# A change to a kernel

A Trainium2 kernel in raw Bass. Each change is traced through the code before it is run; then its result is given, and at the end why.

## The inputs

From the reference program:

~~~python
kernel_name = 'mk_sandwich_d4_jaxref_r8_18dee2'
~~~

The reference program's inputs, by name, type and shape:

~~~text
L0_attn_x: float32 [8, 256, 128]
L0_attn_qkv_w: float32 [128, 384]
L0_attn_qkv_b: float32 [384]
L0_attn_out_w: float32 [128, 128]
L0_attn_out_b: float32 [128]
L0_ffn_sg: float32 [352, 128]
L0_ffn_su: float32 [352, 128]
L0_ffn_sd: float32 [128, 352]
L0_ffn_rg: float32 [7, 352, 128]
L0_ffn_ru: float32 [7, 352, 128]
L0_ffn_rd: float32 [7, 128, 352]
L0_ffn_wr: float32 [7, 128]
L0_ffn_rb: float32 [7]
L1_attn_w_qkv: float32 [128, 384]
L1_attn_w_out: float32 [128, 128]
L1_attn_b_out: float32 [128]
L1_ffn_Wp1: float32 [128, 128]
L1_ffn_bp1: float32 [128]
L1_ffn_Wp2: float32 [128, 8]
L1_ffn_bp2: float32 [8]
L1_ffn_W1: float32 [8, 128, 256]
L1_ffn_b1: float32 [8, 256]
L1_ffn_W2: float32 [8, 256, 128]
L1_ffn_b2: float32 [8, 128]
L1_ffn_Wo: float32 [128, 128]
L1_ffn_bo: float32 [128]
L2_attn_Wq: float32 [128, 1024]
L2_attn_Wk: float32 [128, 256]
L2_attn_Wv: float32 [128, 256]
L2_attn_Wpost: float32 [1024, 128]
L2_ffn_Wp1: float32 [128, 128]
L2_ffn_bp1: float32 [128]
L2_ffn_Wp2: float32 [128, 8]
L2_ffn_bp2: float32 [8]
L2_ffn_W1: float32 [8, 128, 256]
L2_ffn_b1: float32 [8, 256]
L2_ffn_W2: float32 [8, 256, 128]
L2_ffn_b2: float32 [8, 128]
L2_ffn_Wo: float32 [128, 128]
L2_ffn_bo: float32 [128]
L3_attn_Wq: float32 [128, 128]
L3_attn_Wk: float32 [128, 128]
L3_attn_Wv: float32 [128, 128]
L3_attn_Wo: float32 [128, 128]
L3_ffn_centroid: float32 [8, 128]
L3_ffn_Wg: float32 [8, 128, 342]
L3_ffn_bg: float32 [8, 342]
L3_ffn_W1: float32 [8, 128, 342]
L3_ffn_b1: float32 [8, 342]
L3_ffn_W2: float32 [8, 342, 128]
L3_ffn_b2: float32 [8, 128]
~~~

## The kernel

This version passes the check below. Parts that the changes do not touch are left out, as marked.

~~~python
from contextlib import ExitStack
import numpy as np
import concourse.bass as bass
from concourse import mybir
F32 = mybir.dt.float32
F32R = mybir.dt.float32r
U32 = mybir.dt.uint32
I32 = mybir.dt.int32
BF16 = mybir.dt.bfloat16
ALU = mybir.AluOpType
ACT = mybir.ActivationFunctionType
AX = mybir.AxisListType.X
P = 128
SEQS = 8
SEQ = 256
T = SEQ // P
TILES = SEQS * T
NH = 16
NG = 4
HG = NH // NG
# ... lines 21 to 33 left out
class Signal:
# ... lines 35 to 38 left out
    def at(self, i, c, back=0):
# ... lines 40 to 101 left out
        self.ps = ctx.enter_context(nc.psum_tensor(f"{name}_banks", [P, 8, BANK], F32))
# ... lines 103 to 112 left out
class Norm:
# ... lines 114 to 123 left out
    def moments(self, nc, dve, chain, src):
        for j in range(self.n):
            last = nc.vector.bn_stats(self.stats[:, j, :], src(j))
        last.then_inc(chain.next(), 1)
        dve.wait_ge(chain.sem, chain.so_far())
        own_wait(dve, self.waited)
        for j in range(self.n):
            last = nc.vector.bn_aggr(self.mean_var[:, j, :], self.stats[:, j, :])
        last.then_inc(chain.next(), 1)
        dve.wait_ge(chain.sem, chain.so_far())
        nc.vector.tensor_scalar(self.var[:, :], self.mean_var[:, :, 1], EPS, None, ALU.add).then_inc(
            self.var_ready.sem, 1)
    def power(self, nc, pool, i, minus_half):
        pool.wait_ge(self.var_ready.sem, self.var_ready.at(i, 1))
# ... lines 138 to 142 left out
def add_normed(nc, dve, chain, norm, i, x, tile0, f):
    dve.wait_ge(norm.rstd_ready.sem, norm.rstd_ready.at(i, 1))
    for j in range(norm.n):
        last = norm.apply(nc, j, f[:, j, :], f[:, j, :])
    last.then_inc(chain.next(), 1)
    dve.wait_ge(chain.sem, chain.so_far())
    for j in range(norm.n):
        last = nc.vector.tensor_tensor(x[:, tile0 + j, :], x[:, tile0 + j, :], f[:, j, :], ALU.add)
# ... lines 151 to 158 left out
        eng.wait_ge(self.sem, self.n)
def attention8(nc, g, layer, key, prefetch=None, background=None):
    causal, rope = layer == 0, layer == 1
    HS = 3 if causal else 4
    S = 2 * HS
    SCALE = float(D8) ** -0.5
# ... lines 165 to 171 stand in the diff
        ps = st.ps
        at = columns(g.w[key], ATT8[layer])
        spread = st.sb("spread", [P, 16, P], F32R)
        if causal:
            masks = st.sb("masks", [P, 2, BANK], BF16)
            ident16 = st.sb("ident16", [P, P], BF16)
# ... lines 178 to 180 left out
        qk = st.sb("qk", [P, 2 * SEQ])
        rot = st.sb("rot", [P, 2 * SEQ])
        hi = st.sb("hi", [P, 2 * SEQ], F32R)
        lo = st.sb("lo", [P, 2 * SEQ], F32R)
        QT = [st.sb(f"QT{k}", [P, NG, SEQ], F32R) for k in range(3)]
        KT = [st.sb(f"KT{k}", [P, NG, SEQ], F32R) for k in range(3)]
        V = [st.sb(f"V{k}", [P, T, NH, COLS]) for k in range(4)]
        rowmax = [st.sb(f"rowmax{k}", [P, T, NH]) for k in range(2)]
        mrow = [st.sb(f"mrow{h}", [2 * NG, SEQ], F32R) for h in range(2)]
        probs = [st.sb(f"probs{h}", [P, HS, 2, BANK]) for h in range(2)]
        raw = st.sb("raw", [P, NG, SEQ])
        recip = st.sb("recip", [P, T, NH])
# ... lines 193 to 200 left out
        (in_var, in_rstd, y_ready, yT_ps, yT_ready, qk_ps, cos_ready, rot_ps, rot_ready, qk_ready, hi_ready, lo_ready, v_ps,
         v_ready, stack_ps, stack_ready) = (st.sem(n) for n in (
             "in_var", "in_rstd", "y_ready", "yT_ps", "yT_ready", "qk_ps", "cos_ready", "rot_ps", "rot_ready", "qk_ready",
             "hi_ready", "lo_ready", "v_ps", "v_ready", "stack_ps", "stack_ready"))
        (score_ps, rowmax_ready, max_ps, mrow_ready, sT_ps, exp_done, pv_done, raw_ready, picked, cx_ready, cxT_ps,
         cxT_ready, out_ps, f_ready, out_var, out_rstd, fn_ready, x_done) = (st.sem(n) for n in (
             "score_ps", "rowmax_ready", "max_ps", "mrow_ready", "sT_ps", "exp_done", "pv_done", "raw_ready", "picked",
             "cx_ready", "cxT_ps", "cxT_ready", "out_ps", "f_ready", "out_var", "out_rstd", "fn_ready", "x_done"))
        masked = st.sem("masked")
        mrow_placed = [st.sem(f"mrow_placed{h}") for h in range(2)]
        steps = Count(st.sem("dve_steps"))
        Q_HI, Q_LO, K_HI, K_LO = (4 * k for k in range(4))
        valid = range(SEQS)
        SLOTS = SEQS + 5
# ... lines 215 to 220 stand in the diff
            if causal:
                return i, h, {0: (0, 1), 1: (), 2: (2, 3)}[k]
            return i, h, (k,)
        @block.sync
        def _(sp):
            if prefetch:
                prefetch(sp)
            def place(i, h):
                sp.wait_ge(mrow_ready, 2 * i + h + 1)
                for jj in range(2):
                    r = 32 * (2 * pair(i, h) + jj) + ROWS
# ... lines 232 to 239 left out
        def _(pool):
            if causal:
# ... lines 242 to 245 left out
                v = probs[h][:, k, :, :].rearrange("p j (b q) -> p j b q", q=P if k == 2 else SEQ)[:, :, :, 0:P]
                n = v.shape[2]
                nc.gpsimd.affine_select(v, v, [[0, 2], [0, n], [1, P]], ALU.is_ge, zero, base=0,
                                        channel_multiplier=-1).then_inc(masked, 1)
            def step(s, u):
# ... lines 251 to 274 stand in the diff
                                            ALU.add).then_inc(x_done, 1)
            for s in range(SLOTS):
                for u in range(S):
                    step(s, u)
            pool.wait_ge(x_done, SEQS)
        @block.vector
        def _(dve):
            for k in range(4):
                nc.vector.memset(V[k][:, :, :, DV:COLS], 0.0)
                nc.vector.memset(V[k][:, :, :, D8:DV], 1.0).then_inc(constants, 1)
            dve.wait_ge(g.loaded["shared"], 48)
            if causal:
# ... lines 287 to 290 left out
            def moments(k, i, src, done):
                for j in range(T):
                    last = nc.vector.bn_stats(stats[k][:, i, j, :], src(j))
                steps.after(last)
                steps.wait(dve)
                own_wait(dve, st.dve_waited)
                for j in range(T):
                    last = nc.vector.bn_aggr(mv[k][:, i, j, :], stats[k][:, i, j, :])
                steps.after(last)
                steps.wait(dve)
                nc.vector.tensor_scalar(var[k][:, i, :], mv[k][:, i, :, 1], EPS, None, ALU.add).then_inc(done, 1)
            def maxima(i, u):
                h, k = u // HS, u % HS
                j = 2 * pair(i, h)
                dve.wait_ge(score_ps, S * i + u + 1)
                if u == 0 and i >= 2:
                    dve.wait_ge(max_ps, 2 * i - 2)
                rm = rowmax[i % 2].rearrange("p t (j b) -> p t j b", b=HG)
                if causal and k == 0:
                    o, src = rm[:, 0, j:j + 2, :], ps[:, 2:4, :].rearrange("p j (b k) -> p j b k", b=HG)
                else:
# ... lines 312 to 339 stand in the diff
                        dve.wait_ge(constants, 4)
                    if ip >= 4:
                        dve.wait_ge(pv_done, 4 * (ip - 3))
                    vb = at["vb"].rearrange("p (o h d) -> p o h d", o=1, h=NH).to_broadcast([P, T, NH, D8])
                    nc.vector.tensor_tensor(V[ip % 4][:, :, :, 0:D8],
                                            ps[:, 0, 0:SEQ].rearrange("p (t h d) -> p t h d", t=T, h=NH), vb,
                                            ALU.add).then_inc(v_ready, 1)
# ... lines 347 to 353 stand in the diff
                    if i0 >= 2:
                        dve.wait_ge(yT_ps, i0 - 1)
                    for j in range(T):
                        last = nc.vector.tensor_scalar(y[i0 % 2][:, j, :], x[:, i0 * T + j, :], mv["in"][:, i0, j, 0:1],
                                                       rstd["in"][:, i0, j:j + 1], ALU.subtract, ALU.mult)
                    last.then_inc(y_ready, 1)
                if u == DF and i4 in valid:
                    dve.wait_ge(out_rstd, i4 + 1)
                    for j in range(T):
                        last = nc.vector.tensor_scalar(f[i4 % 2][:, j, :], f[i4 % 2][:, j, :], mv["out"][:, i4, j, 0:1],
                                                       rstd["out"][:, i4, j:j + 1], ALU.subtract, ALU.mult)
                    last.then_inc(fn_ready, 1)
                if u == MP and i3 in valid:
                    dve.wait_ge(picked, i3 + 1)
                    c = ps[:, 7, 0:T * NH * DV].rearrange("p (t h d) -> p t h d", t=T, h=NH)
                    steps.after(nc.vector.reciprocal(recip[:, :, :], c[:, :, :, D8]))
                    steps.wait(dve)
                    if i3 >= 1:
                        dve.wait_ge(cxT_ps, i3)
                    nc.vector.tensor_tensor(cx.rearrange("p t (h d) -> p t h d", h=NH), c[:, :, :, 0:D8],
                                            recip.rearrange("p t (h o) -> p t h o", o=1).to_broadcast([P, T, NH, D8]),
                                            ALU.mult).then_inc(cx_ready, 1)
                if u == S - 1 and i3 in valid:
                    dve.wait_ge(out_ps, i3 + 1)
                    if i3 >= 2:
                        dve.wait_ge(x_done, i3 - 1)
# ... lines 380 to 385 stand in the diff
        def stacks(u):
            return {3: (0,), 4: (1, 2), 5: (3,)}.get(u, ()) if causal else {5: (0, 1), 6: (2, 3)}.get(u, ())
        @block.scalar
        def _(act):
            nc.scalar.preload_act_table(ACT.Exp)
            def to_sbuf(i, h, jj):
                m = 4 * i + 2 * h + jj
                act.wait_ge(pv_done, m + 1)
                if i >= 1:
                    act.wait_ge(picked, i)
                nc.scalar.activation(raw[:, 2 * pair(i, h) + jj, :], ps[:, 6, 0:SEQ], ACT.Copy).then_inc(raw_ready, 1)
# ... lines 397 to 402 left out
            def stacked(i, n):
# ... lines 404 to 406 left out
                act.wait_ge(stack_ps, 4 * i + n + 1)
                bank = ps[:, 1 - n % 2, :].rearrange("p (g t) -> p g t", g=2)
                g2 = 2 * (n % 2)
                if n < 2:
                    nc.scalar.activation(QT[i % 3][:, g2:g2 + 2, :], bank, ACT.Copy).then_inc(stack_ready, 1)
# ... lines 412 to 417 stand in the diff
                    act.wait_ge(mrow_placed[h], 32 * i)
                nc.scalar.activation(mrow[h][:, :], ps[0:2 * NG, h, 0:SEQ], ACT.Copy,
                                     scale=-1.0).then_inc(mrow_ready, 1)
            def step(s, u):
                ip, i1, i2, i3 = s - 1, s - 2, s - 3, s - 4
# ... lines 423 to 428 left out
                if u == 0 and ip in valid:
# ... lines 430 to 433 left out
                    nc.scalar.activation(yT[:, :], ps[:, 0, 0:SEQ], ACT.Copy).then_inc(yT_ready, 1)
                if u == 0 and i2 in valid:
                    row(i2, 1)
                if u == MV and ip in valid and rope:
                    act.wait_ge(v_ps, ip + 1)
                    if ip == 0:
                        act.wait_ge(constants, 4)
                    if ip >= 4:
                        act.wait_ge(pv_done, 4 * (ip - 3))
                    nc.scalar.activation(V[ip % 4][:, :, :, 0:D8],
# ... lines 444 to 454 stand in the diff
                    for n in stacks(u):
                        stacked(ip, n)
                if u == MO and i3 in valid:
                    act.wait_ge(cxT_ps, i3 + 1)
                    if i3 >= 1:
                        act.wait_ge(out_ps, i3)
                    nc.scalar.activation(cxT[:, :], ps[:, 7, 0:SEQ], ACT.Copy).then_inc(cxT_ready, 1)
# ... lines 462 to 465 left out
        def _(pe):
# ... lines 467 to 470 left out
            def scores(i1, i2, u):
# ... lines 472 to 485 left out
                for b in range(4):
# ... lines 487 to 500 left out
                    if i1 in valid:
                        q, kk = QT[i1 % 3], KT[i1 % 3]
                        t, gp = (1, k - 1) if causal else (k // 2, k % 2)
                        for x_ in range(2):
# ... lines 505 to 509 left out
                            elif b < 2:
                                last = mm(ps[:, 2 + x_, b * SEQ:(b + 1) * SEQ], q[rows, 2 * gp + b, t * P:(t + 1) * P],
                                          kk[rows, 2 * gp + b, :], start=not causal, stop=(not causal) or b == 1)
                        if b == (3 if causal and k == 0 else 1):
                            last.then_inc(score_ps, 1)
            def values(i, h, unit):
                jj, kt = unit // 2, unit % 2
                j = 2 * pair(i, h) + jj
                m = 4 * i + 2 * h + jj
                if kt == 0:
                    if causal:
# ... lines 521 to 524 left out
                    if m:
                        pe.wait_ge(raw_ready, m)
                for b in range(HG):
                    o = ps[b * COLS:(b + 1) * COLS, 6, :]
                    v = V[i % 4][:, kt, HG * j + b, :]
                    if causal and kt == 1:
                        last = mm(o[:, P:SEQ], v, probs[h][:, 2, jj, b * P:(b + 1) * P], start=False, stop=True)
                    else:
                        last = mm(o[:, 0:SEQ], v, probs[h][:, b // 2 + (0 if causal else 2 * kt), jj, (b % 2) * SEQ:(b % 2 + 1) * SEQ],
# ... lines 534 to 539 stand in the diff
                for t in range(T):
                    last = nc.tensor.transpose(ps[0:2 * NG, h, t * P:(t + 1) * P], rowmax[i % 2][:, t, HG * j:HG * j + 2 * HG],
                                               g.ident[:, :])
                last.then_inc(max_ps, 1)
            def step(s, u):
                ip, i1, i2, i3 = s - 1, s - 2, s - 3, s - 4
# ... lines 546 to 560 left out
                if u == 1 and ip in valid:
# ... lines 562 to 564 left out
                    for k in range(2):
                        last = mm(ps[:, 1, k * SEQ:(k + 1) * SEQ], at["wqk"][:, k * P:(k + 1) * P], yT[:, :],
                                  start=True, stop=True)
                    last.then_inc(qk_ps, 1)
                    for t in range(T):
                        last = mm(ps[:, 0, t * P:(t + 1) * P], yT[:, t * P:(t + 1) * P], at["wv"], start=True, stop=True)
                    last.then_inc(v_ps, 1)
                if u == 2 and ip in valid and rope:
                    pe.wait_ge(cos_ready, ip + 1)
                    for k in range(2):
                        last = mm(ps[:, 1, k * SEQ:(k + 1) * SEQ], at["wrot"][:, k * P:(k + 1) * P], yT[:, :],
                                  start=True, stop=True)
                    last.then_inc(rot_ps, 1)
# ... lines 578 to 602 stand in the diff
                            blk = 2 * (n % 2) + gg
                            o = ps[:, 1 - n % 2, gg * SEQ:(gg + 1) * SEQ]
                            mm(o, spread[:, m_hi + blk, :], hi[:, kq * SEQ:(kq + 1) * SEQ], start=True, stop=False)
                            last = mm(o, spread[:, m_lo + blk, :], lo[:, kq * SEQ:(kq + 1) * SEQ], start=False, stop=True)
                        last.then_inc(stack_ps, 1)
                if u == MO and i3 in valid:
                    pe.wait_ge(cx_ready, i3 + 1)
# ... lines 610 to 612 left out
                if u == MN and i3 in valid:
                    pe.wait_ge(cxT_ready, i3 + 1)
                    for t in range(T):
                        last = mm(ps[:, 7, SEQ + t * P:SEQ + (t + 1) * P], cxT[:, t * P:(t + 1) * P], at["wo"],
# ... lines 617 to 646 left out
MOE = {
# ... lines 648 to 697 left out
def experts(nc, g, layer, key, w, mix=None, bias=None, out=None):
# ... lines 699 to 708 left out
    with ExitStack() as ctx:
        st = Stage(nc, ctx, f"m{layer}")
        ps = st.ps
        at = columns(g.w[key], MOE[layer])
# ... lines 713 to 765 left out
            bias_hi, bias_lo = (st.sb(f"bias_{k}", [BIAS_ROWS, BIAS // BIAS_ROWS], F32R) for k in ("hi", "lo"))
# ... lines 767 to 784 left out
        (t_ps, y_hi_ready, y_lo_ready, gu_ps, gate_ready, h_ready, hT_ps, hT_hi_ready, hT_lo_ready, down_ps, second_ready,
         result_ready, sum_ready, f_ready, out_var, out_rstd, shift_ready, fn_ready, x_done, pe_waited) = (
# ... lines 787 to 814 left out
        bank = 4 if by_distance else 7
# ... lines 816 to 825 left out
        def raw(e):
# ... lines 827 to 863 left out
        def _(pool):
# ... lines 865 to 896 left out
            for kind, r, *t in events:
# ... lines 898 to 914 left out
                if kind == "combine":
                    if not by_distance:
                        pool.wait_ge(parts_loaded[r], 32)
                        a = parts[r]
                        nc.gpsimd.tensor_tensor(a[:, 0, :, :], a[:, 0, :, :], a[:, 1, :, :], ALU.add).then_inc(sum_ready, 1)
# ... lines 920 to 923 left out
        def _(dve):
            dve.wait_ge(loaded, 16)
            nc.vector.tensor_scalar(region[:, :], at["iota"], float(TOKENS), None, ALU.mult).then_inc(region_ready, 1)
            if by_distance:
                nc.vector.memset(ones_f[:, :], 1.0)
                nc.vector.tensor_tensor(c2[:, 0:NE], at["router"], at["router"], ALU.mult).then_inc(c2_ready, 1)
                nc.vector.tensor_scalar(c2[:, 2 * NE:3 * NE], at["router"], -2.0, None, ALU.mult).then_inc(c2_ready, 1)
# ... lines 931 to 940 left out
            def tables():
# ... lines 942 to 948 left out
                if by_distance:
                    dve.wait_ge(bias_high, 1)
                    nc.vector.tensor_tensor(bias_lo[:, :], bias_raw[:, :], bias_hi[:, :].bitcast(F32),
                                            ALU.subtract).then_inc(bias_low, 1)
            def moments(k, r, src, done):
                for j in range(RT):
                    last = nc.vector.bn_stats(stats[k][:, r * RT + j, :], src(j))
                steps.after(last)
                steps.wait(dve)
                own_wait(dve, st.dve_waited)
                for j in range(RT):
                    last = nc.vector.bn_aggr(mv[k][:, r * RT + j, :], stats[k][:, r * RT + j, :])
                steps.after(last)
                steps.wait(dve)
                nc.vector.tensor_scalar(var[k][:, tiles(r)], mv[k][:, tiles(r), 1], EPS, None, ALU.add).then_inc(done, 1)
# ... lines 964 to 966 left out
            def split(e):
                n = split_at[e]
                r = rows_of[2]
                dve.wait_ge(hi_ready, n)
# ... lines 971 to 974 left out
                nc.vector.tensor_tensor(down[0:r, 2, 1, :], raw_rest, down[0:r, 2, 0, :].bitcast(F32),
                                        ALU.subtract).then_inc(split_ready, 1)
# ... lines 977 to 1044 left out
            def gaps(r):
# ... lines 1046 to 1052 left out
                nc.vector.tensor_tensor(gap[k][:, :], best[:, :, 1], best[:, :, 0], ALU.subtract).then_inc(gap_ready, 1)
# ... lines 1054 to 1065 left out
            def share(r):
# ... lines 1067 to 1077 left out
                else:
                    nc.vector.tensor_scalar(yrow[0][:, tiles(r), P + 1], th[k][:, :], -0.5, 0.5, ALU.mult, ALU.add)
                    nc.vector.tensor_scalar(yrow[1][:, tiles(r), P + 1], th[k][:, :], 0.5, 0.5, ALU.mult,
                                            ALU.add).then_inc(share_ready, 1)
# ... lines 1082 to 1123 left out
            def low_y(i):
# ... lines 1125 to 1127 left out
                nc.vector.tensor_tensor(y_lo[i % 3][:, :], ps[:, 4, 0:P], y_hi[i % 3][:, :].bitcast(F32),
                                        ALU.subtract).then_inc(y_lo_ready, 1)
# ... lines 1130 to 1140 left out
            def low_hT(i):
# ... lines 1142 to 1144 left out
                nc.vector.tensor_tensor(hT_lo[i % 2][:, :, :], ps[:, 5, 0:FC * P].rearrange("p (c t) -> p c t", c=FC),
                                        hT_hi[i % 2][:, :, :].bitcast(F32), ALU.subtract).then_inc(hT_lo_ready, 1)
            def results(i):
                kind, b = work[i]
                o = ps[:, 6, 0:2 * P]
                if kind == "shared":
                    dve.wait_ge(second_ready, i + 1)
                    nc.vector.tensor_tensor(shared[:, b, :], o[:, 0:P], shared[:, b, :], ALU.add).then_inc(result_ready, 1)
                    return
                dve.wait_ge(second_ready, i + 1)
                if by_distance:
                    if b >= RB:
                        dve.wait_ge(result_sent[b % RB], 16 * (b // RB))
                    nc.vector.scalar_tensor_tensor(result[b % RB][:, :], o[:, 0:P], yb[b % YB][:, P + 1:P + 2],
                                                   second[i % 2][:, :], ALU.mult, ALU.add).then_inc(result_ready, 1)
                else:
                    nc.vector.tensor_tensor(result[b % RB][:, :], o[:, 0:P], result[b % RB][:, :], ALU.add).then_inc(
                        result_ready, 1)
            def combine(r):
                a = parts[r]
                if by_distance:
                    dve.wait_ge(parts_loaded[r], 32)
                    nc.vector.tensor_tensor(a[:, 0, :, :], a[:, 0, :, :], a[:, 1, :, :], ALU.add).then_inc(f_ready, 1)
                else:
# ... lines 1169 to 1171 left out
                    nc.vector.tensor_tensor(a[:, 0, :, :], a[:, 0, :, :], shared[:, tiles(r), :], ALU.add).then_inc(f_ready, 1)
                dve.wait_ge(f_ready, r + 1)
                moments("out", r, lambda j: a[:, 0, j, :], out_var)
            def residual(r):
                dve.wait_ge(fn_ready, r + 1)
                nc.vector.tensor_tensor(x[:, tiles(r), :], x[:, tiles(r), :], parts[r][:, 1, :, :], ALU.add).then_inc(x_done, 1)
            for n, (kind, r, *_) in enumerate(events):
# ... lines 1179 to 1191 left out
                if kind == "c_res":
                    dve.wait_ge(c_f_ready, r + 1)
                    nc.vector.tensor_tensor(x[:, tiles(r), :], x[:, tiles(r), :],
                                            cf[:, :].rearrange("p (t d) -> p t d", t=RT), ALU.add).then_inc(c_x_done, 1)
# ... lines 1196 to 1233 left out
        def _(act):
            nc.scalar.preload_act_table(ACT.Exp if by_distance else ACT.Silu)
            def split(e):
# ... lines 1237 to 1242 left out
                nc.scalar.activation(down[0:r, 2, 0, :], raw_rest, ACT.Copy).then_inc(hi_ready, 1)
# ... lines 1244 to 1249 left out
            def high_y(i):
# ... lines 1251 to 1253 left out
                nc.scalar.activation(y_hi[i % 3][:, :], ps[:, 4, 0:P], ACT.Copy).then_inc(y_hi_ready, 1)
# ... lines 1255 to 1259 left out
            def high_hT(i):
# ... lines 1261 to 1263 left out
                nc.scalar.activation(hT_hi[i % 2][:, :, :], ps[:, 5, 0:FC * P].rearrange("p (c t) -> p c t", c=FC),
                                     ACT.Copy).then_inc(hT_hi_ready, 1)
            def results(i):
# ... lines 1267 to 1269 left out
                if kind == "shared":
                    nc.scalar.activation(shared[:, b, :], o, ACT.Copy).then_inc(second_ready, 1)
                elif by_distance:
                    if i >= 2:
                        act.wait_ge(result_ready, i - 1)
                    nc.scalar.activation(second[i % 2][:, :], o, ACT.Copy, scale=yb[b % YB][:, P + 1:P + 2]).then_inc(
                        second_ready, 1)
                else:
                    if b >= RB:
                        act.wait_ge(result_sent[b % RB], 16 * (b // RB))
                    nc.scalar.activation(result[b % RB][:, :], o, ACT.Copy).then_inc(second_ready, 1)
            if by_distance:
                act.wait_ge(bias_loaded, 16)
                nc.scalar.activation(bias_hi[:, :], bias_raw[:, :], ACT.Copy).then_inc(bias_high, 1)
            for kind, r, *_ in events:
                if kind == "c_norm":
# ... lines 1286 to 1288 left out
                    nc.scalar.activation(cyT[:, :], ps[:, 0, :], ACT.Copy).then_inc(c_yT_ready, 1)
                if kind == "c_proj":
                    act.wait_ge(c_qk_ps, r + 1)
                    nc.scalar.activation(cqk[r % 2][:, :, :].rearrange("p (b t) c -> p b (t c)", b=2), ps[:, 2:4, :],
                                         ACT.Copy).then_inc(c_qk_ready, 1)
# ... lines 1294 to 1296 left out
                    nc.scalar.activation(cvT[r % 2][:, :], ps[:, 1, :], ACT.Copy).then_inc(c_v_ready, 1)
# ... lines 1298 to 1305 left out
                if kind == "c_zn":
# ... lines 1307 to 1309 left out
                    nc.scalar.activation(ccT[:, :], ps[:, 5, :], ACT.Copy).then_inc(c_cx_ready, 1)
# ... lines 1311 to 1315 left out
                if kind == "norm":
# ... lines 1317 to 1319 left out
                    nc.scalar.activation(yT[r % 2][:, :], ps[:, 7, :], ACT.Copy).then_inc(yT_ready, 1)
                    act.wait_ge(y_ready, r + 1)
                    nc.scalar.activation(yrow[1][:, tiles(r), 0:P], yrow[0][:, tiles(r), 0:P], ACT.Copy).then_inc(copied, 1)
# ... lines 1323 to 1346 left out
        def _(pe):
# ... lines 1348 to 1367 left out
            def channel_scores(r):
# ... lines 1369 to 1373 left out
                qk = cqk[r % 2]
# ... lines 1375 to 1536 left out
SEL = [("nav_w", P), ("nav_b", 1), ("choose_w", NE), ("choose_b", NE), ("wo", P), ("bo", P)]
SEL_EXPERT = [("w1", F_SEL), ("w2", F_SEL), ("b1", F_SEL // P), ("b2", 1)]
def columns(tensor, names):
    at, off = {}, 0
    for name, width in names:
        at[name] = tensor[:, off:off + width]
# ... lines 1543 to 1545 left out
def selected_ffn(nc, g, layer, key, experts_dram, load_next=None):
    x = g.x
    with ExitStack() as ctx:
        st = Stage(nc, ctx, f"f{layer}")
        ps = st.ps
        wb = g.w[key]
        at = columns(wb, SEL)
# ... lines 1553 to 1598 left out
        def _(pool):
# ... lines 1600 to 1603 left out
            def with_bias(i):
                pool.wait_ge(y_ready, i + 1)
                if i >= 2:
                    pool.wait_ge(f_ready, i - 1)
                nc.gpsimd.tensor_tensor(yb[i % 2][:, :, :], y[i % 3][:, :, :],
                                        bo[:, :].rearrange("p (o d) -> p o d", o=1).to_broadcast([P, T, P]),
                                        ALU.add).then_inc(yb_ready, 1)
# ... lines 1611 to 1619 left out
            for s in range(SEQS + 3):
# ... lines 1621 to 1624 left out
                if s - 1 in ahead:
                    i = s - 1
                    pool.wait_ge(out_var, i + 1)
                    nc.gpsimd.tensor_tensor(rstd["out"][:, i, :], var["out"][:, i, :], g.minus_half[:, 0:T],
                                            ALU.pow).then_inc(out_rstd, 1)
                if s - 2 in ahead:
                    i = s - 2
                    pool.wait_ge(t_ready, i + 1)
                    nc.gpsimd.tensor_tensor(x[:, T * i:T * i + T, :], x[:, T * i:T * i + T, :], t[i % 2][:, :, :],
                                            ALU.add).then_inc(x_done, 1)
            pool.wait_ge(x_done, SEQS)
        @block.vector
        def _(dve):
            dve.wait_ge(loaded, 16)
            nc.vector.tensor_scalar(bo[:, :], at["bo"], 0.3, None, ALU.mult).then_inc(bo_ready, 1)
            def moments(k, i, src, done):
                for j in range(T):
                    last = nc.vector.bn_stats(stats[k][:, i, j, :], src(j))
                steps.after(last)
                steps.wait(dve)
                own_wait(dve, st.dve_waited)
                for j in range(T):
                    last = nc.vector.bn_aggr(mv[k][:, i, j, :], stats[k][:, i, j, :])
                steps.after(last)
                steps.wait(dve)
                nc.vector.tensor_scalar(var[k][:, i, :], mv[k][:, i, :, 1], EPS, None, ALU.add).then_inc(done, 1)
# ... lines 1651 to 1669 left out
            nc.vector.tensor_scalar(last_var[:, :], last_mv[:, 1:2], EPS, None, ALU.add).then_inc(last_var_ready, 1)
# ... lines 1671 to 1684 left out
            for s in range(SEQS + 3):
# ... lines 1686 to 1689 left out
                if s - 1 in ahead:
# ... lines 1691 to 1695 left out
                    nc.vector.scalar_tensor_tensor(f[i % 2][:, :, :], ps[:, 6 + i % 2, 0:SEQ].rearrange("p (t d) -> p t d", t=T),
                                                   0.3, yb[i % 2][:, :, :], ALU.mult, ALU.add).then_inc(f_ready, 1)
                    dve.wait_ge(f_ready, i + 1)
# ... lines 1699 to 1705 left out
        def _(act):
            nc.scalar.preload_act_table(ACT.Gelu)
            act.wait_ge(loaded, 16)
            def to_sbuf(i):
# ... lines 1710 to 1712 left out
                nc.scalar.activation(yT[i % 2][:, :], ps[:, i % 2, 0:SEQ], ACT.Copy).then_inc(yT_ready, 1)
            act.wait_ge(y_lastT_ps, 1)
            nc.scalar.activation(y_lastT[:, :], ps[:, 6, 0:SEQS], ACT.Copy).then_inc(y_lastT_ready, 1)
            to_sbuf(0)
            act.wait_ge(nav_ps, 1)
            nc.scalar.activation(nav[:, :], ps[:, 7, 0:SEQS], ACT.Gelu, bias=at["nav_b"]).then_inc(nav_ready, 1)
# ... lines 1719 to 1746 left out
        def _(pe):
# ... lines 1748 to 1760 left out
            mm(ps[:, 7, 0:SEQS], at["nav_w"], y_lastT[:, :], start=True, stop=True).then_inc(nav_ps, 1)
            pe.wait_ge(nav_ready, 1)
            mm(ps[0:SEQS, 6, 0:NE], nav[:, :], at["choose_w"], start=True, stop=True).then_inc(logit_ps, 1)
            for s in range(SEQS + 1):
# ... lines 1765 to 1773 left out
                if s - 1 in ahead:
                    i = s - 1
                    pe.wait_ge(r_ready, i + 1)
                    if i >= 2:
                        pe.wait_ge(f_ready, i - 1)
# ... lines 1779 to 1792 left out
GQA = [("wq", NH * D64), ("wk", NG * P), ("wv", NG * D64), ("wpost", NH * D64)]
def grouped_attention(nc, g, key):
# ... lines 1795 to 1797 left out
    S = PAIRS
    x = g.x
    with ExitStack() as ctx:
        st = Stage(nc, ctx, "a2")
        ps = st.ps
        at = columns(g.w[key], GQA)
# ... lines 1804 to 1806 left out
        Q = {part: [st.sb(f"q_{part}{k}", [P, PAIRS, SEQ], F32R) for k in range(3)] for part in ("hi", "lo")}
        K = {part: [st.sb(f"k_{part}{k}", [P, NG, SEQ], F32R) for k in range(3)] for part in ("hi", "lo")}
# ... lines 1809 to 1816 left out
        both = [st.sb(f"both{k}", [P, 2, SEQ]) for k in range(4)]
# ... lines 1818 to 1829 left out
        (score_ps, rowmax_ready, max_ps, mrow_ready, sT_ps, exp_done, pv_ps, craw_ready, sums_ps, recip_ready, recip_out, factor_ready,
         cx_ready, out_ps, f_ready, out_var, out_rstd, fn_ready, x_done) = (st.sem(n) for n in (
# ... lines 1832 to 1836 left out
        valid = range(SEQS)
# ... lines 1838 to 1843 left out
        def _(sp):
# ... lines 1845 to 1853 left out
            def spread(i):
# ... lines 1855 to 1857 left out
                sp.wait_ge(recip_out, 16 * HG * (i + 1))
# ... lines 1859 to 1873 left out
        def _(pool):
            nc.gpsimd.memset(maxima[:, :, :, :].bitcast(F32), 0.0).then_inc(maxima_clear, 1)
            def key_halves(i, u):
# ... lines 1877 to 1881 left out
                nc.gpsimd.tensor_tensor(both[u % 4][:, :, :], p[:, :, 0, :], p[:, :, 1, :], ALU.add).then_inc(both_ready, 1)
            def step(s, u):
                i0, i4 = s, s - 5
                if s - 3 in valid:
                    key_halves(s - 3, u)
                if u == 1 and i0 in valid:
                    pool.wait_ge(in_var, i0 + 1)
                    nc.gpsimd.tensor_tensor(rstd["in"][:, i0, :], var["in"][:, i0, :], g.minus_half[:, 0:T],
                                            ALU.pow).then_inc(in_rstd, 1)
                if u == 2 and i4 in valid:
                    pool.wait_ge(out_var, i4 + 1)
                    nc.gpsimd.tensor_tensor(rstd["out"][:, i4, :], var["out"][:, i4, :], g.minus_half[:, 0:T],
                                            ALU.pow).then_inc(out_rstd, 1)
                if u == 4 and i4 in valid:
                    pool.wait_ge(fn_ready, i4 + 1)
                    nc.gpsimd.tensor_tensor(x[:, T * i4:T * i4 + T, :], x[:, T * i4:T * i4 + T, :], f[i4 % 2][:, :, :],
                                            ALU.add).then_inc(x_done, 1)
# ... lines 1899 to 1903 left out
        def _(dve):
# ... lines 1905 to 1913 left out
            def moments(k, i, src, done):
                for j in range(T):
                    last = nc.vector.bn_stats(stats[k][:, i, j, :], src(j))
                steps.after(last)
                steps.wait(dve)
                own_wait(dve, st.dve_waited)
                for j in range(T):
                    last = nc.vector.bn_aggr(mv[k][:, i, j, :], stats[k][:, i, j, :])
                steps.after(last)
                steps.wait(dve)
                nc.vector.tensor_scalar(var[k][:, i, :], mv[k][:, i, :, 1], EPS, None, ALU.add).then_inc(done, 1)
            def low_q(i, n):
# ... lines 1926 to 1929 left out
                nc.vector.tensor_tensor(Q["lo"][i % 3][:, 2 * n:2 * n + 2, :], halves(BANK_Q[n]), o,
                                        ALU.subtract).then_inc(q_lo, 1)
            def low_k(i, n):
                dve.wait_ge(k_hi, 2 * i + n + 1)
                o = K["hi"][i % 3][:, 2 * n:2 * n + 2, :].bitcast(F32)
                nc.vector.tensor_tensor(K["lo"][i % 3][:, 2 * n:2 * n + 2, :], halves(BANK_K[n]), o,
                                        ALU.subtract).then_inc(k_lo, 1)
            def normalised(i, n):
                if n == 0:
                    dve.wait_ge(factor_ready, 16 * HG * (i + 1))
# ... lines 1940 to 1942 left out
            def finished(s, u):
                ip, i3, i4 = s - 1, s - 4, s - 5
# ... lines 1945 to 1947 left out
                if u == 1 and i4 in valid:
# ... lines 1949 to 1951 left out
                    nc.vector.tensor_tensor(f[i4 % 2][:, :, :], ps[:, 1, 0:SEQ].rearrange("p (t d) -> p t d", t=T),
                                            y[i4 % 6][:, :, :], ALU.add).then_inc(f_ready, 1)
                    dve.wait_ge(f_ready, i4 + 1)
# ... lines 1955 to 1975 left out
            def step(s, u):
                i0, i1, i3, i4 = s, s - 2, s - 4, s - 5
# ... lines 1978 to 1987 left out
                if u == 1 and i3 in valid:
                    dve.wait_ge(sums_ps, NG * i3 + NG)
                    if i3 >= 1:
                        dve.wait_ge(recip_out, 16 * HG * i3)
                    nc.vector.reciprocal(recip[:, :], ps[:, 7, 0:SEQ]).then_inc(recip_ready, 1)
                if u == 2 and i0 in valid:
                    dve.wait_ge(in_rstd, i0 + 1)
                    if i0 >= 6:
                        dve.wait_ge(f_ready, i0 - 5)
# ... lines 1997 to 2010 left out
        def _(act):
            nc.scalar.preload_act_table(ACT.Exp)
            def high_q(i, n):
# ... lines 2014 to 2016 left out
                nc.scalar.activation(Q["hi"][i % 3][:, 2 * n:2 * n + 2, :], halves(BANK_Q[n]), ACT.Copy).then_inc(q_hi, 1)
            def high_k(i, n):
                act.wait_ge(k_ps, 2 * i + n + 1)
                nc.scalar.activation(K["hi"][i % 3][:, 2 * n:2 * n + 2, :], halves(BANK_K[n]), ACT.Copy).then_inc(k_hi, 1)
            def row(i, j):
# ... lines 2022 to 2026 left out
                nc.scalar.activation(mrow[j % 2][:, :], ps[0:HG, 0, 0:SEQ], ACT.Copy, scale=-1.0).then_inc(mrow_ready, 1)
            def finished(s, u):
                ip, i1, i2 = s - 1, s - 2, s - 3
                if u == 1 and ip in valid:
# ... lines 2031 to 2035 left out
                    nc.scalar.activation(yT[:, :], ps[:, 0, SEQ:2 * SEQ], ACT.Copy).then_inc(yT_ready, 1)
# ... lines 2037 to 2051 left out
            def to_sbuf(i, u):
# ... lines 2053 to 2055 left out
                nc.scalar.activation(craw[i % 2][:, u, :], ps[:, 6, 0:SEQ], ACT.Copy).then_inc(craw_ready, 1)
# ... lines 2057 to 2074 left out
        def _(pe):
# ... lines 2076 to 2158 left out
            def step(s, u):
                ip, i1, i2, i3, i4 = s - 1, s - 2, s - 3, s - 4, s - 5
# ... lines 2161 to 2255 left out
        g.spread, g.masks, g.pick = sb_early("spread"), sb_early("masks"), sb_early("pick")
# ... lines 2257 to 2303 left out
def packed(inputs):
# ... lines 2305 to 2320 left out
    pick = np.zeros((HG, 32, HG, D8 + 1), np.float32)
# ... lines 2322 to 2379 left out
~~~

## The check

Each version is built for the chip and then run in the instruction-level simulator with its race detector on. The run must end, and the outputs must be finite and agree with the reference within bounds. A version can fail by a data race, a semaphore race, a deadlock, NaN or inf, wrong values, a read of memory that it has not written, or a refusal by the build. The simulator fills memory that was never written with NaN and refuses most reads of bytes that still belong to an earlier tile.

## Change 1, to the kernel above

~~~diff
--- before.py
+++ after.py
@@ -165,7 +165,7 @@
     DV = D8 + 1
     COLS = 32
     MQ, MV, MP, MO, MN, MX = (1, 1, 3, 4, 5, 5) if causal else (1, 1, 4, 5, 6, 7)
-    DI, DY, DF, PO, PX = (2, 4, 5, 0, 5) if causal else (3, 6, 7, 0, 7)
+    DI, DY, DF, PX, AK = (0, 2, 2, 3, 2) if causal else (3, 6, 7, 7, 4)
     x = g.x
     with ExitStack() as ctx:
         st = Stage(nc, ctx, f"a{layer}")
@@ -215,6 +215,8 @@
         block = ctx.enter_context(nc.Block())
         def pair(i, h):
             return h ^ (i % 2)
+        def half(k):
+            return slice(k * SEQ, (k + 1) * SEQ)
         def values_at(s, u):
             i, h = (s - 3, 0) if u >= HS else (s - 4, 1)
             k = u % HS
@@ -251,24 +253,27 @@
                 i0, ip, i4 = s, s - 1, s - 5
                 if causal and s - 3 in valid:
                     mask(s - 3, u)
-                if u == PO and i4 in valid:
+                if u == 0 and i4 in valid:
                     pool.wait_ge(out_var, i4 + 1)
                     nc.gpsimd.tensor_tensor(rstd["out"][:, i4, :], var["out"][:, i4, :], g.minus_half[:, 0:T],
                                             ALU.pow).then_inc(out_rstd, 1)
-                if u == DI and i0 in valid:
+                if u == (1 if causal else DI) and i0 in valid:
                     pool.wait_ge(in_var, i0 + 1)
                     nc.gpsimd.tensor_tensor(rstd["in"][:, i0, :], var["in"][:, i0, :], g.minus_half[:, 0:T],
                                             ALU.pow).then_inc(in_rstd, 1)
                 if u == 2 and ip in valid and rope:
                     pool.wait_ge(rot_ready, ip + 1)
                     if ip >= 1:
-                        pool.wait_ge(lo_ready, ip)
-                    nc.gpsimd.tensor_tensor(qk[:, :], qk[:, :], rot[:, :], ALU.add).then_inc(qk_ready, 1)
+                        pool.wait_ge(lo_ready, 2 * ip)
+                    for k in range(2):
+                        nc.gpsimd.tensor_tensor(qk[:, half(k)], qk[:, half(k)], rot[:, half(k)], ALU.add).then_inc(qk_ready, 1)
                 if u == (3 if causal else 4) and ip in valid:
-                    pool.wait_ge(hi_ready, ip + 1)
                     if ip >= 1:
                         pool.wait_ge(stack_ps, 4 * ip)
-                    nc.gpsimd.tensor_tensor(lo[:, :], qk[:, :], hi[:, :].bitcast(F32), ALU.subtract).then_inc(lo_ready, 1)
+                    for k in range(2):
+                        pool.wait_ge(hi_ready, 2 * ip + k + 1)
+                        nc.gpsimd.tensor_tensor(lo[:, half(k)], qk[:, half(k)], hi[:, half(k)].bitcast(F32),
+                                                ALU.subtract).then_inc(lo_ready, 1)
                 if u == PX and i4 in valid:
                     pool.wait_ge(fn_ready, i4 + 1)
                     nc.gpsimd.tensor_tensor(x[:, T * i4:T * i4 + T, :], x[:, T * i4:T * i4 + T, :], f[i4 % 2][:, :, :],
@@ -312,28 +317,29 @@
                     t, b = (1, 2 * (k - 1)) if causal else (k // 2, 2 * (k % 2))
                     o, src = rm[:, t, j:j + 2, b:b + 2], ps[:, 2:4, :].rearrange("p j (b k) -> p j b k", b=2)
                 nc.vector.reduce_max(o, src, AX).then_inc(rowmax_ready, 1)
+            def moments_out(i):
+                dve.wait_ge(f_ready, i + 1)
+                moments("out", i, lambda j: f[i % 2][:, j, :], out_var)
             def step(s, u):
                 i0, ip, i1, i3, i4 = s, s - 1, s - 2, s - 4, s - 5
                 if i1 in valid:
                     maxima(i1, u)
-                if u == 0 and i4 in valid:
-                    dve.wait_ge(f_ready, i4 + 1)
-                    moments("out", i4, lambda j: f[i4 % 2][:, j, :], out_var)
+                if u == 0 and i4 in valid and not causal:
+                    moments_out(i4)
                 if u == DI and i0 in valid:
                     moments("in", i0, lambda j: x[:, i0 * T + j, :], in_var)
                 if u == MQ and ip in valid:
                     dve.wait_ge(qk_ps, ip + 1)
                     if ip >= 1:
-                        dve.wait_ge(lo_ready, ip)
+                        dve.wait_ge(lo_ready, 2 * ip)
                     if rope:
                         nc.vector.tensor_tensor(qk[:, :], ps[:, 1, :], at["cos"], ALU.mult).then_inc(cos_ready, 1)
                     else:
                         if ip >= 1:
-                            dve.wait_ge(hi_ready, ip)
+                            dve.wait_ge(hi_ready, 2 * ip)
                         for k in range(2):
-                            last = nc.vector.tensor_scalar(qk[:, k * SEQ:(k + 1) * SEQ], ps[:, 1, k * SEQ:(k + 1) * SEQ],
-                                                           at["qkb"][:, k:k + 1], None, ALU.add)
-                        last.then_inc(qk_ready, 1)
+                            nc.vector.tensor_scalar(qk[:, half(k)], ps[:, 1, half(k)], at["qkb"][:, k:k + 1], None,
+                                                    ALU.add).then_inc(qk_ready, 1)
                 if u == MV and ip in valid and causal:
                     dve.wait_ge(v_ps, ip + 1)
                     if ip == 0:
@@ -347,7 +353,7 @@
                 if u == MQ + 1 and ip in valid and rope:
                     dve.wait_ge(rot_ps, ip + 1)
                     if ip >= 1:
-                        dve.wait_ge(qk_ready, ip)
+                        dve.wait_ge(qk_ready, 2 * ip)
                     nc.vector.tensor_tensor(rot[:, :], ps[:, 1, :], at["sin"], ALU.mult).then_inc(rot_ready, 1)
                 if u == DY and i0 in valid:
                     dve.wait_ge(in_rstd, i0 + 1)
@@ -380,6 +386,8 @@
                     ob = at["ob"].rearrange("p (o d) -> p o d", o=1).to_broadcast([P, T, P])
                     nc.vector.tensor_tensor(f[i3 % 2][:, :, :], ps[:, 7, SEQ:2 * SEQ].rearrange("p (t d) -> p t d", t=T), ob,
                                             ALU.add).then_inc(f_ready, 1)
+                    if causal:
+                        moments_out(i3)
             for s in range(SLOTS):
                 for u in range(S):
                     step(s, u)
@@ -412,6 +420,12 @@
                 else:
                     nc.scalar.activation(KT[i % 3][:, g2:g2 + 2, :], bank, ACT.Identity,
                                          bias=g.ones_rows[:, :]).then_inc(stack_ready, 1)
+            def high(i, k):
+                act.wait_ge(qk_ready, 2 * i + k + 1)
+                if i >= 1:
+                    act.wait_ge(stack_ps, 4 * i)
+                    act.wait_ge(lo_ready, 2 * i)
+                nc.scalar.activation(hi[:, half(k)], qk[:, half(k)], ACT.Copy).then_inc(hi_ready, 1)
             def row(i, h):
                 act.wait_ge(max_ps, 2 * i + h + 1)
                 if i >= 1:
@@ -444,11 +458,9 @@
                                          ps[:, 0, 0:SEQ].rearrange("p (t h d) -> p t h d", t=T, h=NH),
                                          ACT.Copy).then_inc(v_ready, 1)
                 if u == (2 if causal else 3) and ip in valid:
-                    act.wait_ge(qk_ready, ip + 1)
-                    if ip >= 1:
-                        act.wait_ge(stack_ps, 4 * ip)
-                        act.wait_ge(lo_ready, ip)
-                    nc.scalar.activation(hi[:, :], qk[:, :], ACT.Copy).then_inc(hi_ready, 1)
+                    high(ip, 0)
+                if u == AK and ip in valid:
+                    high(ip, 1)
                 if u == HS and i1 in valid:
                     row(i1, 0)
                 if ip in valid:
@@ -534,6 +546,15 @@
                                   start=kt == 0, stop=kt == T - 1)
                 if kt == T - 1:
                     last.then_inc(pv_done, 1)
+            def pick(i, h):
+                pe.wait_ge(raw_ready, 4 * i + 2 * h + 2)
+                if h == 0 and i >= 1:
+                    pe.wait_ge(f_ready, i)
+                for j in (2 * pair(i, h), 2 * pair(i, h) + 1):
+                    for t in range(T):
+                        o = (t * NH + HG * j) * DV
+                        last = mm(ps[:, 7, o:o + HG * DV], raw[:, j, t * P:(t + 1) * P], g.pick[:, :], start=True, stop=True)
+                return last
             def row_maxima(i, h):
                 pe.wait_ge(rowmax_ready, S * i + (h + 1) * HS)
                 j = 2 * pair(i, h)
@@ -578,25 +599,20 @@
                 if u == HS and i1 in valid:
                     pe.wait_ge(v_ready, min(ip + 1, SEQS))
                     row_maxima(i1, 0)
+                if u == MP - 1 and i3 in valid:
+                    pick(i3, 0)
                 if u == MP and i3 in valid:
-                    pe.wait_ge(raw_ready, 4 * i3 + 4)
-                    if i3 >= 1:
-                        pe.wait_ge(f_ready, i3)
-                    for j in range(NG):
-                        for t in range(T):
-                            o = (t * NH + HG * j) * DV
-                            last = mm(ps[:, 7, o:o + HG * DV], raw[:, j, t * P:(t + 1) * P], g.pick[:, :], start=True, stop=True)
-                    last.then_inc(picked, 1)
+                    pick(i3, 1).then_inc(picked, 1)
                 if ip in valid:
                     for n in stacks(u):
-                        if n == 0:
-                            pe.wait_ge(hi_ready, ip + 1)
-                            pe.wait_ge(lo_ready, ip + 1)
-                        elif n == 1:
+                        if n % 2 == 0:
+                            pe.wait_ge(hi_ready, 2 * ip + n // 2 + 1)
+                            pe.wait_ge(lo_ready, 2 * ip + n // 2 + 1)
+                        if n == 1:
                             pe.wait_ge(v_ready, ip + 1)
                             if i1 in valid:
                                 pe.wait_ge(mrow_ready, 2 * i1 + 1)
-                        else:
+                        if n >= 2:
                             pe.wait_ge(stack_ready, 4 * ip + n - 1)
                         kq, m_hi, m_lo = n // 2, (Q_HI, K_HI)[n // 2], (Q_LO, K_LO)[n // 2]
                         for gg in range(2):
~~~

### Trace

1. The diff in order:
 - Constants: DI, DY, DF and PX are re-timed, AK is new and PO goes. Causal: DI=0, DY=2, DF=2, PX=3, AK=2. Rope: DI=3, DY=6, DF=7, PX=7, AK=4.
 - `half(k)` names columns 256k to 256k+255.
 - Pool: rstd "out" at u 0 and rstd "in" at u 1 (causal). The qk add and lo subtraction go by halves, two increments of `qk_ready`/`lo_ready` per sequence.
 - DVE: `moments_out` moves to u=5 (causal), waits become `2 * ip`, and causal qk increments once per half.
 - ACT: `high(i, k)` gives two `hi_ready` increments per sequence.
 - PE: `pick` splits bank 7 work over MP-1 and MP. Stack waits go by half, in banks 1 and 0.

2. Re-timing, causal, S=6. DVE (s,0) runs moments "in", Pool (s,1) waits `in_var >= i0+1`, and DVE (s,2) waits `in_rstd >= i0+1`. At s=0 this is 1, 1, 1. Does Pool (s,1) need anything from DVE (s,2)? The printed waits at Pool (s,0) and (s,1) are `out_var` and `in_var`, produced at (s-1,5) and (s,0). The mask's waits are left out; its data is exp output of the same or an earlier unit. No cycle is visible.

3. Output norm, causal. `moments_out(i3)` at (s,5) produces `out_var` = s-3. Pool (s+1,0) waits with i4=s-4 for s-3, and DVE (s+1,2) then normalises. Pool (s+1,3) adds to x. The last sequence, 7, has moments at s=11 and x add at s=12, which is inside SLOTS=13. Is `f[i3%2]` free at (s,5)? The line `dve.wait_ge(x_done, i3 - 1)` covers sequence i3-2, added at (s-1,3). Closed by that wait.

4. Counts per half. `high(i,k)` waits `qk_ready >= 2i+k+1`: for i=0, 1 and 2; for i=7, 15 and 16. Pool lo waits `hi_ready >= 2ip+k+1`. Reuse of `hi` waits `stack_ps >= 4i` and `lo_ready >= 2i`, both full counts. DVE's overwrite of qk waits `lo_ready >= 2*ip` and, in causal, `hi_ready >= 2*ip`. The rot reuse waits `qk_ready >= 2*ip`. All SBUF buffers are released by full counts.

5. Split pick. `pick(i,0)` waits `raw_ready >= 4i+2`, which covers m=4i and 4i+1, exactly the pairs `2*pair(i,0)` and the next. Bank 7 columns for both halves span 2·16·9=288, overlapping the old output at 256 and above. `f_ready >= i` shows that output i-1 has been read by DVE. `pick(i,1)` waits 4i+4 and its last matmul raises `picked`. The Trainium skill says matmuls start and complete in program order, so one increment covers both calls. Writes are single start/stop matmuls, so clearing bits harms nothing. `raw` is not rewritten before `picked >= i`. This closes.

6. Stack n=0. The code is now `if n % 2 == 0: pe.wait_ge(hi_ready, 2 * ip + n // 2 + 1)`, with the same for lo. It writes `o = ps[:, 1 - n % 2, gg * SEQ:(gg + 1) * SEQ]`, so n=0 fills bank 1 columns 0–255 and 256–511. Before the change, the whole `hi_ready` and `lo_ready` also showed that DVE had read all of bank 1. Who now shows that columns 256–511 have been read?

7. The reader in causal is DVE at u=1: `nc.vector.tensor_scalar(qk[:, half(k)], ps[:, 1, half(k)], ...)` for k=0 and then k=1, each with its own `qk_ready`. Run s=1, ip=0:
 - k=0 raises `qk_ready` to 1.
 - `high(0,0)` waits for 1 and raises `hi_ready` to 1.
 - Pool's k=0 lo waits `hi_ready >= 1` and raises `lo_ready` to 1.
 - PE at u=3 waits `hi_ready >= 1` and `lo_ready >= 1`, then writes bank 1 whole.
 Nothing in this chain passes through DVE's k=1 read, whose increment takes `qk_ready` to 2.

8. Does another PE wait close it? At u==HS=3, before the stacks, `row_maxima(i1, 0)` waits `rowmax_ready >= S*i1 + 3`. That increment is DVE's maxima at (s,2), behind both reads on that queue, which the skill calls strict FIFO. For s=2 it waits for 3, and for s=8 for 39; these trips are closed. But it is under `if u == HS and i1 in valid`, and at s=1, i1=-1. So neither that wait nor the `v_ready` wait beside it is issued.

9. Other candidates at s=1. ACT's `high(0,1)` does wait `qk_ready >= 2`, but it follows `high(0,0)`, and PE and Pool need only the first increment. Pool's earlier wait at (1,1) is `in_var >= 2`, raised by DVE at (1,0), before the reads. The `v_ready` wait belongs to n=1 at u=4, after n=0 has been issued. PE's u=1 block writes bank 1 itself and `qk_ps` points the other way. The left-out PE lines 546–560 stand ahead of the u=1 block in the step; what they wait on cannot be read, but i1, i2 and i3 are all invalid at s=1. On the printed lines nothing orders the k=1 read against the write.

10. Rope has no such gap: cos and rot read all of bank 1 in single instructions. Pool waits `rot_ready >= ip+1` before its first half, so any `hi_ready` implies both reads are done.

11. Stack n=2 also writes bank 1, after `stack_ready >= 4ip+1` and the second-half hi/lo counts, so that access is ordered. n=3 and bank 0 keep `stack_ready >= 4ip+2`. n=1 keeps `v_ready`.

12. Weighing: the counts balance, no cycle is visible and the shapes fit. The fault is in layer 0, slot s=1: PE's n=0 stack write to bank 1 columns 256–511 against DVE's read of those columns. In time the detour through ACT and Pool probably lets the read finish first, so values would likely be right. The detector judges ordering, however, and PSUM makes the same pair a bank conflict. The forecast is a data race in the first causal stage.

Verdict before the run: it fails with a data race (chance of passing: 12 in 100).

### Result

The version failed with a data race.

~~~text
PsumBankConflict: PSUM bank conflict (core 0): PE WRITE(a0_banks) and the earlier DVE READ(a0_banks) both use PSUM bank 1, partitions 0-31, and nothing orders them: the earlier instruction is DVE instruction #29 and engine PE is only synchronized with DVE instructions through #28.
Prior Instruction I-381 : DVE TensorScalarPtr out=[dt.float32@a0_qk_set+256:[[512, 128], [1, 256]]] in=[dt.float32@a0_banks_set+768:[[4096, 128], [1, 256]], dt.float32@w_att0_set+769:[[770, 128], [1, 1]]] op0=AluOpType.add reverse0=False op1=AluOpType.bypass reverse1=False apply_transpose=False is_tensor_scalar_addr=False is_scalar_tensor_tensor=False is_tensor_tensor_scan=False negate_second_output=False  update:S[a0_qk_ready]++1
Current Instruction I-1220 :  PE Matmult wait:S[a0_lo_ready]>=1 out=[dt.float32@a0_banks_set+512:[[4096, 128], [1, 256]]] in=[dt.float32r@a0_hi_set:[[512, 128], [1, 256]], dt.float32r@a0_spread_set:[[2048, 128], [1, 128]]] start_tensor_calc=True stop_tensor_calc=False tile_size=(128, 128) tile_position=(0, 0) 
~~~

## Trying a fix

Steps 6 to 9 found it: DVE #29 (I-381, bank 1 columns 256-511, raising `qk_ready`) is unordered before PE's I-1220. I-1220 writes columns 0-255; sharing bank 1 suffices. PE needs causal `qk_ready >= 2 * ip + 2` before n=0; the half-wise `hi`/`lo` waits can stay.

~~~diff
--- before.py
+++ after.py
@@ -609,4 +609,6 @@
                             pe.wait_ge(hi_ready, 2 * ip + n // 2 + 1)
                             pe.wait_ge(lo_ready, 2 * ip + n // 2 + 1)
+                        if causal and n == 0:
+                            pe.wait_ge(qk_ready, 2 * ip + 2)
                         if n == 1:
                             pe.wait_ge(v_ready, ip + 1)
~~~

In causal, DVE alone raises `qk_ready`, twice per sequence, so 2 at ip=0 and 16 at ip=7 cover both bank 1 reads. Those reads stand at u=1 and need only `qk_ps` and earlier releases, while PE waits at u=3, so no cycle appears. Later increments follow the counted ones on DVE's queue. No memory is added. The remaining risk is a second fault in left-out lines or in the re-timed norms, which the early stop could have hidden. Chance of passing: 86 in 100.

The patched version passed the check.

The run confirms that the wait, restricted to causal stage n=0, cures the race and that the check meets no second fault; the patched version was not run on a chip. It gives up only the start of n=0 before DVE's second read, which one bank does not allow anyway. From s=2 the `row_maxima` wait already gave this order. No other printed place needs the same mend. The re-timing and the split pick passed only as part of the whole.

## Why change 1 failed

The deciding rule, in the message and on the Trainium skill's PSUM page, is that accesses of two engines must be ordered by bank and quadrant, not by address.

In the passing kernel the single `qk_ready` increment sat on the second read, and `hi_ready >= ip + 1` inherited it, so PE waited for both reads.

A real overlap on the chip raises `PSUM_COLLISION`. Whether it would occur was not run.

The trace in hindsight. Steps 6 to 9 decided it.

Step 12 names a later pair: "PE's n=0 stack write to bank 1 columns 256–511" is the `gg == 1` matmul, which the same missing order leaves open. The reported write is the earlier `gg == 0` matmul, which meets the read only by bank.

Step 2's remark on the mask's data rested on left-out lines, and step 9 left PE lines 546–560 open. The message settles the latter doubt for the reported pair. The pass of the patched version settles the re-timing and the split pick for the simulator only.

To carry over. When one completion increment is split into per-half increments, check every wait that also stood for the release of the whole source, here a PSUM bank. Trace the first trip separately, where guarded waits are skipped, and compare two engines' PSUM accesses by bank and quadrant rather than by column.
